# A change to a kernel

A Trainium2 kernel in raw Bass. Each change is traced through the code before it is run; then its result is given, and at the end why.

## The inputs

The reference program's inputs, by name, type and shape:

~~~text
x: float32 [2, 512, 512]
ctx_768: float32 [2, 8192, 384]
L0_xattn_Wq: float32 [512, 512]
L0_xattn_bq: float32 [512]
L0_xattn_Wk: float32 [384, 512]
L0_xattn_bk: float32 [512]
L0_xattn_Wv: float32 [384, 512]
L0_xattn_bv: float32 [512]
L0_xattn_W1: float32 [512, 1024]
L0_xattn_b1: float32 [1024]
L0_xattn_W2: float32 [1024, 512]
L0_xattn_b2: float32 [512]
L0_attn_ln1_g: float32 [512]
L0_attn_ln1_b: float32 [512]
L0_attn_ln2_g: float32 [512]
L0_attn_ln2_b: float32 [512]
L0_attn_rms_w: float32 [512]
L0_attn_in_proj_w: float32 [512, 1024]
L0_attn_conv_w: float32 [512, 4]
L0_attn_conv_b: float32 [512]
L0_attn_x_proj_w: float32 [512, 96]
L0_attn_dt_proj_w: float32 [64, 512]
L0_attn_dt_proj_b: float32 [512]
L0_attn_A_log: float32 [512, 16]
L0_attn_D_param: float32 [512]
L0_attn_out_proj_w: float32 [512, 512]
L0_attn_ffn_w1: float32 [512, 2048]
L0_attn_ffn_b1: float32 [2048]
L0_attn_ffn_w2: float32 [2048, 512]
L0_attn_ffn_b2: float32 [512]
L0_ffn_W_fc: float32 [2048, 512]
L0_ffn_b_fc: float32 [2048]
L0_ffn_A_fc: float32 [16, 512]
L0_ffn_B_fc: float32 [2048, 16]
L0_ffn_W_proj: float32 [512, 2048]
L0_ffn_b_proj: float32 [512]
L0_ffn_A_proj: float32 [16, 2048]
L0_ffn_B_proj: float32 [512, 16]
~~~

## The kernel

This version passes the check below. Parts that the changes do not touch are left out, as marked.

~~~python
from contextlib import ExitStack
import numpy as np
import concourse.bass as bass
from concourse import mybir
P = 128
F32 = mybir.dt.float32
F32R = mybir.dt.float32r
ALU = mybir.AluOpType
ACT = mybir.ActivationFunctionType
AX = mybir.AxisListType
NB = 2
NTOK = 512
NT = NTOK // P
D = 512
KD = D // P
SEQ = 8192
CD = 384
KC = CD // P
NH = 16
HD = D // NH
HG = P // HD
NG = NH // HG
CH = 1024
NCH = SEQ // CH
MT = CH // P
BLK = CH // 512
SCALE = 1.0 / float(np.sqrt(HD))
HE = HD + 1
SROWS = 3 * HD + 2
F1 = 2 * D
F2 = 4 * D
# ... lines 32 to 39 left out
Q_PARTS = 4
# ... lines 41 to 43 left out
NGB = NCH * NG
NGT = NB * NGB
UPG = HG * MT
UNITS = NGT * UPG
A_UNITS = NT * BLK
A_AHEAD = UPG + 9
WORK_BANKS = 2
S_BANK = 2
S_BANKS = 3
DEN_BANK = 5
O_BANK = 6
SIDE_BANK = 7
# ... lines 56 to 68 stand in the diff
NSUM = 4
RUNS = NGT * MT // NSUM
# ... lines 71 to 85 stand in the diff
    if u + A_AHEAD < NGT * HG * A_UNITS:
        items.append(("A", u + A_AHEAD))
    if u % UPG == M_STEP and u // UPG + 1 < NGT:
        items.append(("M", u // UPG + 1))
    if i >= T_LAG and (i - T_LAG) % UPG < 2 and (i - T_LAG) // UPG < NGT:
        items.append((("T", "D")[(i - T_LAG) % UPG], (i - T_LAG) // UPG))
    return items
def side_at(i):
# ... lines 94 to 108 stand in the diff
    n = SIDE_POS[x]
# ... lines 110 to 116 stand in the diff
    _seen[side_bank(_x)] = _x
FREED = {x: sum(y[0] == x[0] for y in list(SIDE_POS)[:n + 1]) for x, n in SIDE_POS.items()}
S_STEP = 2
# ... lines 120 to 122 left out
PAIRS = NB * S_ALL
# ... lines 124 to 146 left out
def stage(b, name):
    n = {"ln_q_T": NT, "q": KD, "att_T": NT, "xw1": F1 // P, "xw2": NT, "rms_T": NT, "xz": 2 * KD, "dbc": 1,
# ... lines 149 to 153 left out
SEGMENTS = [
    ((2, 3, 4, 5), stage(0, "ln_q_T") + stage(0, "q") + stage(1, "ln_q_T") + stage(1, "q")),
# ... lines 156 to 167 left out
for _banks, _units in SEGMENTS:
    for _n, _x in enumerate(_units):
        _k = _banks[_n % len(_banks)]
        UNIT_BANK[_x], UNIT_NTH[_x] = _k, _used[_k]
        _used[_k] += 1
        if _x[1] != "ssm":
            _signalled[_k] += 1
            READY_AT[_x] = _signalled[_k]
K = 1024
def emit(nc, t_in, out):
    with ExitStack() as ctx:
        def sem(name):
            return ctx.enter_context(nc.semaphore(name))
# ... lines 181 to 186 stand in the diff
        s_eps = sem("s_eps")
        s_negA = sem("s_negA")
        s_mhalf = sem("s_mhalf")
        s_small = sem("s_small")
        s_qw = [[sem(f"s_qw{i}{j}") for j in range(Q_PARTS)] for i in range(2)]
        s_absmax = sem("s_absmax")
# ... lines 193 to 199 stand in the diff
        s_x = sem("s_x")
        s_wq = sem("s_wq")
        s_var = [sem(f"s_var{b}") for b in range(NB)]
        s_std = [sem(f"s_std{b}") for b in range(NB)]
        s_ready = [sem(f"s_ready{i}") for i in range(8)]
        s_free = [sem(f"s_free{i}") for i in range(8)]
        s_norm = [sem(f"s_norm{b}") for b in range(NB)]
# ... lines 207 to 211 left out
        s_oload = [sem(f"s_oload{b}") for b in range(NB)]
        s_reset = sem("s_reset")
        s_ones = sem("s_ones")
        s_zero = sem("s_zero")
        s_ctx = [sem(f"s_ctx{i}") for i in range(2)]
        s_work = sem("s_work")
        s_wfree = sem("s_wfree")
        s_side = sem("s_side")
        s_kfree = sem("s_kfree")
        s_vfree = sem("s_vfree")
# ... lines 222 to 231 left out
        s_xr = [sem(f"s_xr{b}") for b in range(NB)]
        s_sb = sem("s_sb")
        s_exp = sem("s_exp")
        s_pv = sem("s_pv")
# ... lines 236 to 259 left out
        ps = ctx.enter_context(nc.psum_tensor("ps", [P, 8, 512], F32))
        ident = sb("ident", [P, P])
        ones = sb("ones", [P, HD])
        cols = sb("cols", [P, 96])
        stats = [sb(f"stats{b}", [P, NT, 6]) for b in range(NB)]
        mv = [sb(f"mv{b}", [P, NT, 2]) for b in range(NB)]
        std = [sb(f"std{b}", [P, NT]) for b in range(NB)]
        msq = [sb(f"msq{b}", [P, NT]) for b in range(NB)]
# ... lines 268 to 271 left out
        at = 0
        for n, k in (("bq", KD), ("bk", KD), ("b1", F1 // P), ("conv_w", KD * TAPS), ("conv_b", KD),
                     ("dt_b", KD), ("Dp", KD), ("ffn_b1", F2 // P), ("b_fc", F2 // P), ("eps", 1)):
            COL[n] = (at, k)
            at += k
        def col(n, i=0):
            return cols[:, COL[n][0] + i:COL[n][0] + i + 1]
# ... lines 279 to 294 stand in the diff
        xq = sb("xq", [P, NT, D], c=qscope)
        xqT = sb("xqT", [P, KD, NTOK], c=qscope)
        QH = sb("QH", [P, KD, NTOK], F32R, qscope)
        QL = sb("QL", [P, KD, NTOK], F32R, qscope)
        qscope.close()
        pf = sb("pf", [P, P_SLOTS, HG * NTOK], c=att)
        psum = sb("psum", [P, 2, HG * NTOK], c=att)
        ot = sb("ot", [P, NTOK], c=att)
        dt_ = sb("dt_", [P, NTOK], c=att)
        pm = sb("pm", [P, HG * NT, BLK], c=att)
        mc = sb("mc", [P, HG * NT], c=att)
        mn = sb("mn", [P, HG * NT], c=att)
        dm = sb("dm", [P, HG * NT], c=att)
        nm = sb("nm", [P, HG * NT], c=att)
        al = sb("al", [P, HG * NT], c=att)
        Th = sb("Th", [HG * NT, P], F32R, att)
        Tl = sb("Tl", [HG * NT, P], F32R, att)
        att.close()
        def place(name, at, shape, dt=F32):
            with ExitStack() as c:
                if at:
                    sb("below_" + name, [P, at], mybir.dt.uint8, c)
                return sb(name, shape, dt, c)
        def pair(name, at, shape, dt=F32):
            return [place(f"{name}{b}", at + 8 * K * b, shape, dt) for b in range(NB)]
        x_res = pair("x_res", 0, [P, NT, D])
        tn = pair("tn", 16 * K, [P, NT, D])
        dx = pair("dx", 16 * K, [P, KD, NTOK])
        tTl = pair("tTl", 16 * K, [P, KD, NTOK], F32R)
        tT = pair("tT", 32 * K, [P, KD, NTOK])
        hr = pair("hr", 32 * K, [P, NT, D])
        delta = pair("delta", 32 * K, [P, KD, NTOK])
        tTh = pair("tTh", 32 * K, [P, KD, NTOK], F32R)
        xa = pair("xa", 48 * K, [P, NT, D])
# ... lines 329 to 370 left out
        def proj_weights(f):
            return qB[f // (F2 // P // 2)][:, f % (F2 // P // 2) * D:(f % (F2 // P // 2) + 1) * D]
        block = ctx.enter_context(nc.Block())
        def barrier(eng, n):
            eng.drain().then_inc(s_bar, 1)
            eng.wait_ge(s_bar, 5 * (n + 1))
        def unit_ready(eng, w):
            eng.wait_ge(s_ready[UNIT_BANK[w]], READY_AT[w])
        def unit_free(eng, w):
            eng.wait_ge(s_free[UNIT_BANK[w]], UNIT_NTH[w] + 1)
        def unit_emptied(eng, w):
            eng.wait_ge(s_free[UNIT_BANK[w]], UNIT_NTH[w] + 2)
        def convolved(eng, b):
            if b == 0:
                eng.wait_ge(s_xc, KD)
            else:
                unit_emptied(eng, (b, "conv", KD - 1))
        def piece_loaded(eng, n):
            eng.wait_ge(s_ring[n % RING], 16 * (n // RING + 1))
        def piece_used(eng, n):
            b, p = divmod(n, PER_BATCH)
            if p < PIECES_1:
                unit_ready(eng, (b, "ffn1", PIECE * p + PIECE - 1))
            elif p < PER_BATCH - 1:
                eng.wait_ge(s_piece, b * (PIECES_1 - 1) + p - PIECES_1 + 1)
            else:
                unit_ready(eng, (b, "ffn2", NT - 1))
        def work_count(x):
            return WORK_POS[x] + 1
        def work_bank(x):
            return ps[:, WORK_POS[x] % WORK_BANKS, :]
        def side_count(x):
            return SIDE_POS[x] + 1
        def side_freed(eng, x):
# ... lines 405 to 410 stand in the diff
            sp.dma_start(negA[:], t_in["A_log"].rearrange("(k p) n -> p k n", p=P)).then_inc(s_small, 16)
            def load_x(b):
                sp.dma_start(xin[:], t_in["x"][b:b + 1].rearrange("b (t p) d -> p (b t) d", p=P)
                             ).then_inc(s_x, 16)
            def load_context(c, i):
                half = slice(i * CH // 2, (i + 1) * CH // 2)
                b, at = divmod(c * CH + i * (CH // 2), SEQ)
# ... lines 418 to 429 stand in the diff
                unit_emptied(sp, (0, "q", g))
                for j in range(HG):
                    hi = QH[j * HD:(j + 1) * HD, g, :].bitcast(F32)
                    lo = QL[j * HD:(j + 1) * HD, g, :].bitcast(F32)
                    for r, src in enumerate((hi, hi, lo)):
                        sp.dma_start(qs[r * HD:(r + 1) * HD, g * HG + j, :].bitcast(F32), src
                                     ).then_inc(s_qs[g], 16)
            def next_queries(g):
                sp.wait_ge(s_sb, UPG * (NGB - NG + g + 1))
                for j in range(HG):
                    hi, lo = (q_rows[a, j * HD:(j + 1) * HD, g, :] for a in range(2))
                    for r, src in enumerate((hi, hi, lo)):
                        sp.dma_start(qs[r * HD:(r + 1) * HD, g * HG + j, :].bitcast(F32), src
                                     ).then_inc(s_qs[g], 16)
            def save_out(b, g):
                r = slice(g * HG * NT, (g + 1) * HG * NT)
                sp.wait_ge(s_wfree, work_count(("D", b * NGB + NGB - NG + g)) + WORK_BANKS)
                sp.dma_start(o_rows[b, :, r, :], Oacc[:, r, :]).then_inc(s_osave, 16)
            def stack_keys(g):
                side_freed(sp, ("K", g, 1))
                for j in range(HG):
# ... lines 451 to 457 stand in the diff
                for r, src in enumerate((Th, Tl)):
                    sp.dma_start(qs[3 * HD + r:3 * HD + r + 1, g % NG * HG:(g % NG + 1) * HG, :]
                                 .rearrange("o j n -> o (j n)").bitcast(F32), src[:].bitcast(F32)
                                 ).then_inc(s_mrow[g % NG], 16)
            for g in range(2):
                stack_keys(g)
            max_rows(0)
            for g in range(NG):
# ... lines 466 to 488 stand in the diff
            barrier(sp, 0)
            def load_out(b):
                sp.dma_start(oin[b][:], o_rows[b]).then_inc(s_oload[b], 16)
            def load_residual(b):
                sp.dma_start(x_res[b][:], t_in["x"][b:b + 1].rearrange("b (t p) d -> p (b t) d", p=P)
                             ).then_inc(s_xr[b], 16)
            load_out(0)
            sp.dma_start(m1b[:, 4:5, :], t_in["m1b"][:, 4:5, :]).then_inc(s_w["bv"], 16)
            for i in range(2):
                sp.dma_start(xw1[:, i, :, :], t_in["W1"][:, i * F1 // 2:(i + 1) * F1 // 2]
                             .rearrange("(k p) n -> p k n", p=P)).then_inc(s_w["w1"], 16)
            load_out(1)
            sp.dma_start(xw2[:], t_in["W2"].rearrange("(k p) n -> p k n", p=P)).then_inc(s_w["w2"], 16)
            load_residual(0)
            sp.dma_start(m1b[:, 0:4, :], t_in["m1b"][:, 0:4, :]).then_inc(s_w["m1b"], 16)
            sp.dma_start(w_in[:], t_in["in_proj"].rearrange("(k p) n -> p k n", p=P)).then_inc(s_w["in"], 16)
            sp.dma_start(w_x[:], t_in["x_proj"].rearrange("(k p) n -> p k n", p=P)).then_inc(s_w["m2s"], 16)
            sp.dma_start(w_dt[:], t_in["dt_proj"]).then_inc(s_w["m2s"], 16)
            load_residual(1)
            sp.dma_start(m3b[:], t_in["m3b"][:, 0:2, :]).then_inc(s_w["m3b"], 16)
            sp.dma_start(row[:].unsqueeze(1), t_in["m3b"][:, 2:3, :]).then_inc(s_w["row"], 16)
# ... lines 510 to 549 left out
            def load_integers(i, dst, parts):
# ... lines 551 to 553 left out
                src = t_in[name].rearrange("(k p) n -> p k n", p=P)
                for at, part in enumerate(parts):
                    sp.dma_start(dst[:, at * n:(at + 1) * n].rearrange("p (k n) -> p k n", k=k),
                                 src[:, part * k:(part + 1) * k, :]).then_inc(s_qw[i][part], 16)
# ... lines 558 to 561 left out
            for name, dst in (("A_fcT", lAf), ("A_projT", lAp)):
                sp.dma_start(dst[:], t_in[name].rearrange("(k p) n -> p k n", p=P)).then_inc(s_w["lora"], 16)
            for name, dst in (("B_fcT", lBf), ("B_projT", lBp)):
                sp.dma_start(dst[:], t_in[name]).then_inc(s_w["lora"], 16)
# ... lines 566 to 574 left out
            sp.dma_start(row[:].unsqueeze(1), t_in["m3b"][:, 3:4, :]).then_inc(s_w["row"], 16)
            for b in range(NB):
# ... lines 577 to 579 left out
            sp.wait_ge(s_out, NB * NT * 16)
        @block.gpsimd
        def _(pool):
            pool.memset(ident[:], 0.0).then_inc(s_ident, 1)
            pool.wait_ge(s_ident, 1)
            pool.affine_select(out=ident[:], in_=ident[:], compare_op=ALU.not_equal, fill=1.0, base=0,
                               pattern=[[-1, P]], channel_multiplier=1).then_inc(s_ident, 1)
            pool.memset(Oacc[:], 0.0).then_inc(s_zero, 1)
# ... lines 588 to 594 stand in the diff
                pool.wait_ge(s_alpha, of + 1)
                if of >= NG:
                    pool.wait_ge(s_wfree, work_count(("D", of - NG)) + WORK_BANKS)
                if of // NG == NCH:
                    pool.wait_ge(s_osave, (of % NG + 1) * 16)
                r = slice(of % NG * HG * NT, (of % NG + 1) * HG * NT)
# ... lines 601 to 603 left out
            for run in range(RUNS):
                if run * NSUM % MT == 0:
                    rescale(run * NSUM // MT)
# ... lines 607 to 621 left out
        def _(dve):
# ... lines 623 to 649 left out
            def normalise(b, t, n, src, dst, gain=None, shift=None, rms=False, signal=None):
                mean, root = mv[b][:, t, 0:1], std[b][:, t:t + 1]
# ... lines 652 to 656 left out
                else:
                    last = dve.tensor_scalar(dst[:, t, :], src[:, t, :], mean, root, ALU.subtract,
                                             ALU.mult)
                    if gain is not None:
                        link(last)
                        link(dve.tensor_tensor(dst[:, t, :], dst[:, t, :], gain, ALU.mult))
                        last = dve.tensor_tensor(dst[:, t, :], dst[:, t, :], shift, ALU.add)
                if signal is not None:
# ... lines 665 to 667 left out
            def turned(b, stage, dst):
                for t in range(NT):
                    unit_ready(dve, (b, stage, t))
                    w = (b, stage, t)
                    empties(dve.tensor_copy(dst[:, :, t * P:(t + 1) * P],
# ... lines 673 to 675 left out
            def normalised(b):
                dve.wait_ge(s_x, b * 16 + 16)
                if b > 0:
                    unit_emptied(dve, (b - 1, "ln_q_T", NT - 1))
                for t in range(NT + 1):
                    if t < NT:
                        ahead = spread_of(b, t, xin)
                    if t > 0:
                        normalise(b, t - 1, before, xin, xq, signal=s_norm[b])
                    before = ahead
            def queries(b):
                for g in range(KD):
# ... lines 688 to 690 left out
                        dve.wait_ge(s_qs[g], 16 * 3 * HG)
                    dve.tensor_scalar(QH[:, g, :], bank(w), col("bq", g), None, ALU.add
                                      ).then_inc(s_qsplit, 1)
# ... lines 694 to 702 stand in the diff
                dve.scalar_tensor_tensor(KL[:, part], ps[:, side_bank(x), :], col("bk", x[1] % NG),
                                         KH[:, part].bitcast(F32), ALU.add, ALU.subtract
                                         ).then_inc(s_kfree, 1)
            def empty(x):
                dve.wait_ge(s_work, work_count(x))
                src = work_bank(x)
                if x[0] == "A":
                    of, n = divmod(x[1], HG * A_UNITS)
                    dve.tensor_reduce(pm[:, n // BLK, n % BLK:n % BLK + 1], src, AX.X, ALU.max
                                      ).then_inc(s_wfree, 1)
                    if n == HG * A_UNITS - 1:
                        new_max(x, of)
                elif x[0] == "M":
# ... lines 716 to 718 left out
                    dve.tensor_tensor(Tl[:], rows, Th[:].bitcast(F32), ALU.subtract
                                      ).then_inc(s_wfree, 1)
                else:
                    g = x[1] % NG
                    o = Oacc[:, g * HG * NT:(g + 1) * HG * NT, :].rearrange("p (j t) e -> p j t e", j=HG)
                    if x[0] == "T":
                        dve.wait_ge(s_resc, x[1] + 1)
                        o = o[:, :, :, 0:HD]
                        parts = src.rearrange("p (t j d) -> p j t d", t=NT, j=HG)
                    else:
                        o = o[:, :, :, HD]
                        parts = src.rearrange("p (t j d) -> p j t d", t=NT, j=HG)[:, :, :, 0]
                    dve.tensor_tensor(o, o, parts, ALU.add).then_inc(s_wfree, 1)
            def new_max(x, of):
                n_fin = of * 3
# ... lines 734 to 736 left out
                g = of % NG
                r = slice(g * HG * NT, (g + 1) * HG * NT)
# ... lines 739 to 742 left out
                dve.tensor_tensor(dm[:], m_run[:, r], mn[:], ALU.subtract).then_inc(s_dm, 1)
                dve.wait_ge(s_dm, of + 1)
                fin_link(dve.tensor_copy(m_run[:, r], mn[:]), 3)
                if of // NG == NCH - 1:
                    dve.memset(m_run[:, r], LOWEST).then_inc(s_reset, 1)
                    dve.wait_ge(s_reset, g + 1)
            for nth, (x, pieces) in enumerate(LEAD_IN):
                if nth == 2:
                    queries(0)
                    unit_emptied(dve, (0, "q", KD - 1))
                if nth == 6:
                    turned(1, "ln_q_T", xqT)
# ... lines 755 to 766 stand in the diff
            def attended(b):
                dve.wait_ge(s_oload[b], 16)
                link(dve.reciprocal(rden[:].unsqueeze(2), oin[b][:, :, HD:HE]))
                if b == 0:
                    dve.wait_ge(s_w["bv"], 16)
                for t in range(NT):
                    o = oin[b][:].rearrange("p (h t) e -> p h t e", t=NT)[:, :, t, 0:HD]
                    r = rden[:].rearrange("p (h t) -> p h t", t=NT)[:, :, t:t + 1]
                    link(dve.tensor_tensor(tn[b][:, t, :].rearrange("p (h d) -> p h d", h=NH), o,
                                           r.broadcast_to([P, NH, HD]), ALU.mult))
                    dve.tensor_tensor(tn[b][:, t, :], tn[b][:, t, :], m1b[:, 4, :], ALU.add).then_inc(s_norm[b], 1)
            var_of = {}
            def half_norm(b, h):
                k, second = divmod(h, 2)
# ... lines 781 to 928 left out
            def split_lora(src, dst):
                hi, lo = dst[:, :, 0, 0, :], dst[:, :, 0, 1, :]
# ... lines 931 to 934 left out
            def largest(i, srcs):
                n = KD * F2 // Q_PARTS
                for part in range(Q_PARTS):
                    src, at = srcs[part * len(srcs) // Q_PARTS], part % (Q_PARTS // len(srcs))
                    dve.wait_ge(s_qw[i][part], 16)
# ... lines 940 to 988 left out
            def halved(b):
                for t in range(NT):
# ... lines 991 to 993 left out
                    hi, lo = (x[b][:, :, t * P:(t + 1) * P] for x in (tTh, tTl))
                    link(dve.tensor_copy(hi, src))
                    empties(dve.tensor_tensor(lo, src, hi.bitcast(F32), ALU.subtract), w)
            def split_hid(b, f):
                unit_emptied(dve, (b, "fc", f))
                link(dve.tensor_copy(hidH[:, f, :], hid(f)))
                dve.tensor_tensor(hidL(f), hid(f), hidH[:, f, :].bitcast(F32), ALU.subtract).then_inc(s_hsplit, 1)
# ... lines 1001 to 1048 left out
        def _(act):
# ... lines 1050 to 1054 left out
            roots = [0] * NB
            def root(b, t):
                roots[b] += 1
                act.wait_ge(s_var[b], roots[b])
# ... lines 1059 to 1067 stand in the diff
                    act.wait_ge(s_resc, of)
                act.activation(al[:], dm[:], ACT.Exp, scale=SCALE).then_inc(s_alpha, 1)
            def take_side(x):
                act.wait_ge(s_side, side_count(x))
                src = ps[:, side_bank(x), :]
                if x[0] == "K":
                    if x[1] > 0:
                        keys_stacked(act, x[1] - 1)
# ... lines 1076 to 1083 stand in the diff
                if j == 0 and tile >= P_SLOTS:
                    old = tile - P_SLOTS
                    act.wait_ge(s_pv, (old + 1))
                    act.wait_ge(s_sum, old // NSUM * ADDS + max(old % NSUM, 1))
                act.activation(pf[:, tile % P_SLOTS, j * NTOK:(j + 1) * NTOK], ps[:, S_BANK + u % S_BANKS, :],
                               ACT.Exp, scale=SCALE).then_inc(s_exp, 1)
            def take_out(of):
                act.wait_ge(s_pv, MT * (of + 1))
                act.copy(ot[:], ps[:, O_BANK, :]).then_inc(s_ot, 1)
            def take_sums(of):
# ... lines 1094 to 1110 stand in the diff
                    take_sums(i // UPG - 1)
                for x in work_at(i):
                    if x[0] == "M":
# ... lines 1114 to 1120 left out
            def turned(b, stage, dst):
                for t in range(NT):
                    w = (b, stage, t)
                    unit_ready(act, w)
                    act.copy(dst[:, :, t * P:(t + 1) * P], bank(w).rearrange("p (k n) -> p k n", k=KD)
# ... lines 1126 to 1132 left out
            def inner(f):
                w = (1, "xz", f)
                unit_ready(act, w)
                act.copy(xip[:, f, TAPS:TAPS + NTOK], bank(w)).then_inc(s_free[UNIT_BANK[w]], 1)
# ... lines 1137 to 1141 left out
            def take_dbc(b):
# ... lines 1143 to 1145 left out
                act.copy(dbc[:], bank(w)[0:RK + 2 * NS, :]).then_inc(s_free[UNIT_BANK[w]], 1)
# ... lines 1147 to 1180 left out
            def beside(j):
# ... lines 1182 to 1187 left out
                if j == TURN_1 + 1:
                    act.wait_ge(s_hr, NB)
# ... lines 1190 to 1241 left out
            for f in range(F2 // P):
                fed(1, f)
                if f < NT:
                    root(0, f)
            for f in range(F2 // P):
                gelu(0, f)
            for t in range(NT):
                root(1, t)
# ... lines 1250 to 1252 left out
        def _(pe):
            pe.wait_ge(s_ident, 2)
            pe.wait_ge(s_small, 32)
            def turn(b, stage, src, base):
                for t in range(NT):
                    w = (b, stage, t)
                    pe.wait_ge(s_norm[b], base + t + 1)
                    unit_free(pe, w)
                    for f in range(KD):
                        last = pe.transpose(bank(w)[:, f * P:(f + 1) * P], src[:, t, f * P:(f + 1) * P],
                                            ident[:])
                    last.then_inc(s_ready[UNIT_BANK[w]], 1)
            def turned(b, stage):
                unit_emptied(pe, (b, stage, NT - 1))
            def product(w, pairs):
                unit_free(pe, w)
                for i, (lhsT, rhs) in enumerate(pairs):
# ... lines 1270 to 1273 left out
            def fill_side(x, pieces):
                dst = ps[:, side_bank(x), :]
                g, i = x[1] % NG, x[2]
# ... lines 1277 to 1295 stand in the diff
                dst = work_bank(x)
                if x[0] == "A":
                    of, n = divmod(x[1], HG * A_UNITS)
                    j, (t, i) = n // A_UNITS, divmod(n % A_UNITS, BLK)
                    h = of % NG * HG + j
                    if n == 0:
# ... lines 1302 to 1308 stand in the diff
                elif x[0] == "T":
                    pe.wait_ge(s_ot, x[1] + 1)
                    for t in range(NT):
                        last = pe.transpose(dst[:, t * P:(t + 1) * P], ot[:, t * P:(t + 1) * P], ident[:])
                else:
                    pe.wait_ge(s_dt, x[1] + 1)
                    for t in range(NT):
                        last = pe.transpose(dst[:, t * P:(t + 1) * P], dt_[:, t * P:(t + 1) * P], ident[:])
                last.then_inc(s_work, 1)
            def scores(u):
                g, n = divmod(u, UPG)
                m, j = divmod(n, HG)
                h = g % NG * HG + j
                if n == 0:
# ... lines 1323 to 1337 stand in the diff
            def sums(run):
                g, r = divmod(run, MT // NSUM)
                if r == 0 and g > 0:
                    pe.wait_ge(s_dt, g)
                pe.wait_ge(s_sum, (run + 1) * ADDS)
                for j in range(HG):
                    last = pe.matmul(ps[j * HD:(j + 1) * HD, DEN_BANK, :], ones[:],
                                     psum[:, run % 2, j * NTOK:(j + 1) * NTOK], start=(r == 0),
                                     stop=(r == MT // NSUM - 1))
                last.then_inc(s_den, 1)
            def burst(n):
                if n < BURSTS:
                    for tile in range(BURST * n, BURST * (n + 1)):
                        values(tile)
                run, rest = divmod(BURST * n, NSUM)
# ... lines 1353 to 1370 stand in the diff
                    fill_side(x, pieces)
            for g in range(KD):
                unit_emptied(pe, (1, "q", g))
            for u in range(SB_AHEAD):
                scores(u)
            fill_side(*LEAD_PIECES)
            for i in range(STEPS):
                if i + SB_AHEAD < UNITS:
# ... lines 1379 to 1381 left out
                    scores(i + SB_AHEAD)
# ... lines 1383 to 1567 left out
def kernel(**inputs):
# ... lines 1569 to 1600 left out
    arrays, t_in = {}, {}
    for name, a in data.items():
        a = _np.ascontiguousarray(a)
        arrays[f"in_{name}"] = a
        t_in[name] = nc.dram_tensor(f"in_{name}", a.shape, _mybir.dt.from_np(a.dtype), kind="ExternalInput").ap()
# ... lines 1606 to 1609 left out
~~~

## The check

Each version is built for the chip and then run in the instruction-level simulator with its race detector on. The run must end, and the outputs must be finite and agree with the reference within bounds. A version can fail by a data race, a semaphore race, a deadlock, NaN or inf, wrong values, a read of memory that it has not written, or a refusal by the build. The simulator fills memory that was never written with NaN and refuses most reads of bytes that still belong to an earlier tile. The race detector takes semaphore waits and drains, with what follows from them, as order. Queue order serves between TensorE's matmuls and transposes, except in the row-tile case below; on another engine it does not order a compute instruction's write after an earlier compute instruction's read, whatever the distance. It also counts as data races, when nothing orders them, two engines on one PSUM bank and 32-partition quadrant, reads included; two matmuls from different row tiles of one tiling mode into one bank and quadrant; and two Pool instructions in which different Q7 cores both read or both write the same 16 partitions, the cores being counted from each operand's start partition. A wait on an engine's compute instruction covers its earlier compute instructions. Most reads of SBUF or PSUM bytes last written under another tensor's name are refused, padding included.

## Change 1, to the kernel above

~~~diff
--- before.py
+++ after.py
@@ -56,13 +56,19 @@
 SB_AHEAD = 2
 M_STEP = UPG - 6
 T_LAG = UPG + 12
-SIDE_UNITS = [("K", 0), ("K", 1), ("V", 0), ("V", 1)]
+SIDE_UNITS = [("K", 0), ("V", 0), ("K", 1), ("V", 1)]
 SIDE_AHEAD = 2
 SIDE_SPAN = UPG // len(SIDE_UNITS)
 SIDE_STEPS = SIDE_SPAN - 1
-SIDE_EARLY = 5
-PIECES = 4 * KC
-PIECES_AT = [range(r * PIECES // SIDE_STEPS, (r + 1) * PIECES // SIDE_STEPS) for r in range(SIDE_STEPS)]
+SIDE_EARLY = 13
+TERMS = 3 * KC
+VM = 2
+PIECES = {"K": TERMS, "V": VM * TERMS}
+PIECES_AT = {kind: [range(r * n // SIDE_STEPS, (r + 1) * n // SIDE_STEPS) for r in range(SIDE_STEPS)]
+             for kind, n in PIECES.items()}
+KS = 3
+SPLIT_AT = {"hi": {34: [(0, 0), (0, 1)], 42: [(0, 2)], 58: [(1, 0), (1, 1)], 60: [(1, 2)]},
+            "lo": {42: [(0, 0)], 50: [(0, 1), (0, 2)], 66: [(1, 0), (1, 1)], 68: [(1, 2)]}}
 P_SLOTS = 4
 BURST = 2
 BURSTS = NGT * MT // BURST
@@ -71,15 +77,17 @@
 ADDS = NSUM - 1
 STEPS = (NGT - 1) * UPG + T_LAG + 2
 def lead_in():
-    side = [(kind, g, i) for kind, g in (("K", 0), ("V", 0), ("V", 1), ("K", 1)) for i in range(2)]
+    side = [(kind, g, i) for kind, g in (("K", 0), ("V", 0), ("V", 1), ("K", 1)) for i in range(2)] + [("K", 2, 0)]
     a = [("A", n) for n in range(A_AHEAD + SB_AHEAD)]
     first = HG * A_UNITS + 4
     work = a[:first] + [("M", 0)] + a[first:]
-    order = [(x, range(PIECES)) for x in side[:6]]
+    order = [(x, range(PIECES[x[0]])) for x in side[:6]]
     for n, x in enumerate(work):
         order.append((x, None))
-        if n < 2 * PIECES:
-            order.append((side[6 + n // PIECES], range(n % PIECES, n % PIECES + 1)))
+        if n < 2 * TERMS:
+            order.append((side[6 + n // TERMS], range(n % TERMS, n % TERMS + 1)))
+        elif first - 2 <= n < first - 2 + TERMS:
+            order.append((side[8], range(n - first + 2, n - first + 3)))
     return side, work, order
 def work_at(i):
     u, items = i + SB_AHEAD, []
@@ -94,15 +102,22 @@
     n, r = divmod(i + SB_AHEAD + SIDE_EARLY, SIDE_SPAN)
     g, n = divmod(n, len(SIDE_UNITS))
     if g + SIDE_AHEAD < NGT and r < SIDE_STEPS:
-        return (SIDE_UNITS[n][0], g + SIDE_AHEAD, SIDE_UNITS[n][1]), PIECES_AT[r]
+        return (SIDE_UNITS[n][0], g + SIDE_AHEAD, SIDE_UNITS[n][1]), PIECES_AT[SIDE_UNITS[n][0]][r]
     return None
+def last_piece(x, pieces):
+    return pieces[-1] == PIECES[x[0]] - 1
+def splits_at(part, i):
+    u = i + SB_AHEAD
+    c = u // (NG * UPG) + 1
+    return [(c, h, f) for h, f in SPLIT_AT[part].get(u % (NG * UPG), []) if c < NB * NCH]
 LEAD_SIDE, LEAD_WORK, LEAD_IN = lead_in()
-LEAD_PIECES = ("K", SIDE_AHEAD, 0), range(PIECES)
+LEAD_PIECES = ("V", SIDE_AHEAD, 0), range(PIECES["V"])
 WORK_POS, SIDE_POS = {}, {}
 for _x in LEAD_WORK + [x for i in range(STEPS) for x in work_at(i)]:
     WORK_POS[_x] = len(WORK_POS)
 for _x in LEAD_SIDE + [(k, g, i) for g in range(SIDE_AHEAD, NGT) for k, i in SIDE_UNITS]:
-    SIDE_POS[_x] = len(SIDE_POS)
+    if _x not in SIDE_POS:
+        SIDE_POS[_x] = len(SIDE_POS)
 WORK_N, SIDE_N = len(WORK_POS), len(SIDE_POS)
 assert WORK_N % WORK_BANKS == 0
 def side_bank(x):
@@ -110,7 +125,7 @@
     return (O_BANK, SIDE_BANK)[n % 2] if n < len(LEAD_SIDE) else SIDE_BANK
 def side_ends(i):
     part = side_at(i)
-    return part[0] if part and part[1][-1] == PIECES - 1 else None
+    return part[0] if part and last_piece(*part) else None
 BEFORE_IN_BANK, _seen = {}, {}
 for _x in SIDE_POS:
     BEFORE_IN_BANK[_x] = _seen.get(side_bank(_x))
@@ -181,6 +196,7 @@
         def sb(name, shape, dt=F32, c=ctx):
             return c.enter_context(nc.sbuf_tensor(name, shape, dt))
         q_rows = nc.dram_tensor("q_rows", (2, P, KD, NTOK), F32, kind="Internal").ap()
+        wk_rows = nc.dram_tensor("wk_rows", (NG, P, 2, KC, P), F32, kind="Internal").ap()
         o_rows = nc.dram_tensor("o_rows", (NB, P, NH * NT, HE), F32, kind="Internal").ap()
         bc_rows = nc.dram_tensor("bc_rows", (NB, 2, NS * NTOK), F32, kind="Internal").ap()
         s_ident = sem("s_ident")
@@ -193,7 +209,15 @@
         s_allmax = sem("s_allmax")
         s_quant = sem("s_quant")
         s_hsplit = sem("s_hsplit")
-        s_wkv = sem("s_wkv")
+        s_wk = sem("s_wk")
+        s_wv = sem("s_wv")
+        s_whi = sem("s_whi")
+        s_wlo = sem("s_wlo")
+        s_wsave = sem("s_wsave")
+        s_wkg = sem("s_wkg")
+        s_ones2 = sem("s_ones2")
+        s_chi = [sem(f"s_chi{i}") for i in range(2)]
+        s_clo = [sem(f"s_clo{i}") for i in range(2)]
         s_vch = sem("s_vch")
         s_pre = sem("s_pre")
         s_bar = sem("s_bar")
@@ -279,16 +303,28 @@
         def bank(w):
             return ps[:, UNIT_BANK[w], :]
         att = ExitStack()
-        Wk = sb("Wk", [P, KC, D], c=att)
-        Wv = sb("Wv", [P, KC, D], c=att)
+        Wkg = sb("Wkg", [P, 2, KC, P], F32R, att)
+        Wvh = sb("Wvh", [P, KC, D], F32R, att)
+        with ExitStack() as c:
+            Wv = sb("Wv", [P, KC, D], c=c)
+        Wvl = sb("Wvl", [P, KC, D], F32R, att)
         qs = sb("qs", [P, NH, NTOK], F32R, att)
         Oacc = sb("Oacc", [P, NH * NT, HE], c=att)
         m_run = sb("m_run", [P, NH * NT], c=att)
-        ks = sb("ks", [P, NH, CH], F32R, att)
+        with ExitStack() as c:
+            sb("first_keys", [P, (KS - 1) * HG, CH], F32R, c)
+            Wkh = sb("Wkh", [P, KC, D], F32R, c)
+            with ExitStack() as lo:
+                Wk = sb("Wk", [P, KC, D], c=lo)
+            Wkl = sb("Wkl", [P, KC, D], F32R, c)
+        ks = sb("ks", [P, KS * HG, CH], F32R, att)
         KH = sb("KH", [P, CH], F32R, att)
         KL = sb("KL", [P, CH], F32R, att)
-        cT = sb("cT", [P, KC, CH], c=att)
-        V = sb("V", [P, NG, MT * HG, HD], c=att)
+        cTh = sb("cTh", [P, KC, CH], F32R, att)
+        with ExitStack() as c:
+            cT = sb("cT", [P, KC, CH], c=c)
+        cTl = sb("cTl", [P, KC, CH], F32R, att)
+        V = sb("V", [P, 2, MT, 2 * HG * HD], c=att)
         qscope = ExitStack()
         Wq = sb("Wq", [P, KD, D], c=qscope)
         xin = sb("xin", [P, NT, D], c=qscope)
@@ -405,6 +441,11 @@
             eng.wait_ge({"K": s_kfree, "V": s_vfree}[x[0]], FREED[x])
         def keys_stacked(eng, g):
             eng.wait_ge(s_ks[g % NG], (g // NG + 1) * (48 * HG))
+        def keys_of(g, j):
+            return g % KS * HG + j
+        def context_split(eng, x, f):
+            half = x[2] if x[0] == "K" else x[1] % 2
+            eng.wait_ge(s_clo[half], x[1] // NG * KC + f + 1)
         @block.sync
         def _(sp):
             sp.dma_start(cols[:, 0:COL["eps"][0]], t_in["cols"]).then_inc(s_small, 16)
@@ -418,12 +459,11 @@
                 sp.dma_start(cT[:, :, half], t_in["ctxT"][b:b + 1, :, at:at + CH // 2]
                              .rearrange("b (k p) m -> p (b k) m", p=P)).then_inc(s_ctx[i], 16)
             load_x(0)
-            for name, dst in (("Wk", Wk[:]), ("Wv", Wv[:])):
-                sp.dma_start(dst, t_in[name].rearrange("(k p) n -> p k n", p=P)).then_inc(s_wkv, 16)
-                if name == "Wk":
-                    for i in range(2):
-                        load_context(0, i)
-                    sp.dma_start(Wq[:], t_in["Wq"].rearrange("(k p) n -> p k n", p=P)).then_inc(s_wq, 16)
+            sp.dma_start(Wk[:], t_in["Wk"].rearrange("(k p) n -> p k n", p=P)).then_inc(s_wk, 16)
+            for i in range(2):
+                load_context(0, i)
+            sp.dma_start(Wq[:], t_in["Wq"].rearrange("(k p) n -> p k n", p=P)).then_inc(s_wq, 16)
+            sp.dma_start(Wv[:], t_in["Wv"].rearrange("(k p) n -> p k n", p=P)).then_inc(s_wv, 16)
             sp.wait_ge(s_norm[0], NT)
             load_x(1)
             for g in range(NG):
@@ -451,7 +491,7 @@
                     hi = KH[j * HD:(j + 1) * HD, :].bitcast(F32)
                     lo = KL[j * HD:(j + 1) * HD, :].bitcast(F32)
                     for r, src in enumerate((hi, lo, hi)):
-                        sp.dma_start(ks[r * HD:(r + 1) * HD, g % NG * HG + j, :].bitcast(F32), src
+                        sp.dma_start(ks[r * HD:(r + 1) * HD, keys_of(g, j), :].bitcast(F32), src
                                      ).then_inc(s_ks[g % NG], 16)
             def max_rows(g):
                 sp.wait_ge(s_wfree, work_count(("M", g)) + WORK_BANKS)
@@ -466,23 +506,34 @@
                 unit_emptied(sp, (1, "q", g))
             for a, src in enumerate((QH, QL)):
                 sp.dma_start(q_rows[a], src[:].bitcast(F32)).then_inc(s_qsave, 16)
+            sp.wait_ge(s_wlo, 1)
+            for a, src in enumerate((Wkh, Wkl)):
+                for g in range(NG):
+                    sp.dma_start(wk_rows[g, :, a], src[:, :, g * P:(g + 1) * P].bitcast(F32)).then_inc(s_wsave, 16)
             sp.wait_ge(s_qsave, 32)
+            sp.wait_ge(s_wsave, 2 * NG * 16)
             for g in range(NGT):
-                more = g % NG == 1 and g // NG + 1 < NB * NCH
+                more = g // NG + 1 < NB * NCH
                 if NGB - NG < g <= NGB:
                     next_queries(g - NGB + NG - 1)
                 if NGB - NG + 2 <= g < NGB + 2:
                     save_out(0, g - NGB + NG - 2)
                 if g + SIDE_AHEAD < NGT:
                     stack_keys(g + SIDE_AHEAD)
-                if more:
-                    sp.wait_ge(s_side, side_count(("V", g + 2, 0)))
+                if g == 0:
+                    sp.wait_ge(s_ones, KS)
+                    sp.dma_start(ks[3 * HD:SROWS, (KS - 1) * HG:KS * HG, :].bitcast(F32),
+                                 ks[3 * HD:SROWS, 0:HG, :].bitcast(F32)).then_inc(s_ones2, 16)
+                if g + SIDE_AHEAD + 1 < NGT:
+                    sp.dma_start(Wkg[:].bitcast(F32), wk_rows[(g + SIDE_AHEAD + 1) % NG]).then_inc(s_wkg, 16)
+                if g % NG == 0 and more:
+                    sp.wait_ge(s_side, side_count(("K", g + 3, 0)))
                     load_context(g // NG + 1, 0)
+                if g % NG == 1 and more:
+                    sp.wait_ge(s_side, side_count(("V", g + 2, 1)))
+                    load_context(g // NG + 1, 1)
                 if g + 1 < NGT:
                     max_rows(g + 1)
-                if more:
-                    sp.wait_ge(s_side, side_count(("V", g + 2, 1)))
-                    load_context(g // NG + 1, 1)
             for g in range(NG):
                 save_out(1, g)
             sp.wait_ge(s_osave, 2 * NG * 16)
@@ -588,7 +639,7 @@
             pool.wait_ge(s_zero, 1)
             pool.memset(ones[:], 1.0).then_inc(s_ones, 1)
             pool.wait_ge(s_ones, 1)
-            for g in range(NG):
+            for g in range(KS - 1):
                 pool.memset(ks[3 * HD:SROWS, g * HG:(g + 1) * HG, :].bitcast(F32), 1.0).then_inc(s_ones, 1)
                 pool.wait_ge(s_ones, g + 2)
             def rescale(of):
@@ -694,9 +745,23 @@
                     dve.wait_ge(s_qsplit, b * NG + (g + 1))
                     dve.scalar_tensor_tensor(QL[:, g, :], bank(w), col("bq", g), QH[:, g, :].bitcast(F32),
                                              ALU.add, ALU.subtract).then_inc(s_free[UNIT_BANK[w]], 1)
+            def low_context(c, i, f):
+                part = slice(i * CH // 2, (i + 1) * CH // 2)
+                dve.wait_ge(s_chi[i], c * KC + f + 1)
+                dve.tensor_tensor(cTl[:, f, part], cT[:, f, part], cTh[:, f, part].bitcast(F32),
+                                  ALU.subtract).then_inc(s_clo[i], 1)
+            def low_weights(n, lo, whole, hi):
+                dve.wait_ge(s_whi, n + 1)
+                dve.tensor_tensor(lo[:], whole[:], hi[:].bitcast(F32), ALU.subtract).then_inc(s_wlo, 1)
             normalised(0)
+            low_weights(0, Wkl, Wk, Wkh)
+            for f in range(KC):
+                low_context(0, 0, f)
             turned(0, "ln_q_T", xqT)
+            for f in range(KC):
+                low_context(0, 1, f)
             normalised(1)
+            low_weights(1, Wvl, Wv, Wvh)
             def low_keys(x):
                 dve.wait_ge(s_kvh, FREED[x])
                 part = slice(x[2] * 512, (x[2] + 1) * 512)
@@ -755,12 +820,14 @@
                     queries(1)
                 if pieces is None:
                     empty(x)
-                elif x[0] == "K" and pieces[-1] == PIECES - 1:
+                elif x[0] == "K" and last_piece(x, pieces):
                     low_keys(x)
             for i in range(STEPS):
                 x_low = side_ends(i - 1)
                 for x in work_at(i):
                     empty(x)
+                for part in splits_at("lo", i):
+                    low_context(*part)
                 if x_low and x_low[0] == "K":
                     low_keys(x_low)
             barrier(dve, 0)
@@ -1059,9 +1126,21 @@
                 act.activation(std[b][:, t:t + 1], msq[b][:, t:t + 1], ACT.Sqrt, bias=col("eps")
                                ).then_inc(s_std[b], 1)
             act.wait_ge(s_eps, 1)
-            for b in range(NB):
-                for t in range(NT):
-                    root(b, t)
+            def high_context(c, i, f):
+                part = slice(i * CH // 2, (i + 1) * CH // 2)
+                act.wait_ge(s_ctx[i], 16 * (c + 1))
+                act.copy(cTh[:, f, part], cT[:, f, part]).then_inc(s_chi[i], 1)
+            for t in range(NT):
+                root(0, t)
+            act.wait_ge(s_wk, 16)
+            act.copy(Wkh[:], Wk[:]).then_inc(s_whi, 1)
+            for i in range(2):
+                for f in range(KC):
+                    high_context(0, i, f)
+            for t in range(NT):
+                root(1, t)
+            act.wait_ge(s_wv, 16)
+            act.copy(Wvh[:], Wv[:]).then_inc(s_whi, 1)
             def shrink(of):
                 act.wait_ge(s_dm, of + 1)
                 if of > 0:
@@ -1076,8 +1155,11 @@
                     act.activation(KH[:, x[2] * 512:(x[2] + 1) * 512], src, ACT.Identity,
                                    bias=col("bk", x[1] % NG)).then_inc(s_kvh, 1)
                 else:
-                    v = V[:, x[1] % NG, x[2] * 16:(x[2] + 1) * 16, :]
-                    act.copy(v.rearrange("p m d -> p (m d)"), src).then_inc(s_vfree, 1)
+                    pair, q = x[1] // 2, x[1] % 2 * 2 + x[2]
+                    if q == 0 and pair >= 2:
+                        act.wait_ge(s_pv, MT * (2 * pair - 2))
+                    act.copy(V[:, pair % 2, q * VM:(q + 1) * VM, :].rearrange("p m d -> p (m d)"), src
+                             ).then_inc(s_vfree, 1)
             def probabilities(u):
                 act.wait_ge(s_sb, (u + 1))
                 tile, j = divmod(u, HG)
@@ -1094,17 +1176,22 @@
                 act.wait_ge(s_den, MT // NSUM * (of + 1))
                 act.copy(dt_[:], ps[:, DEN_BANK, :]).then_inc(s_dt, 1)
             for x, pieces in LEAD_IN:
-                if pieces is not None and pieces[-1] == PIECES - 1:
+                if pieces is not None and last_piece(x, pieces):
                     take_side(x)
             shrink(0)
             act.wait_ge(s_qsave, 32)
             for u in range(SB_AHEAD):
                 probabilities(u)
             for i in range(STEPS):
-                if side_ends(i - 1):
-                    take_side(side_ends(i - 1))
+                side = side_ends(i - 1)
+                if side and side[0] == "K":
+                    take_side(side)
                 if i + SB_AHEAD < UNITS:
                     probabilities(i + SB_AHEAD)
+                if side and side[0] == "V":
+                    take_side(side)
+                for part in splits_at("hi", i):
+                    high_context(*part)
                 if i % UPG == 1 and 1 <= i // UPG <= NGT:
                     take_out(i // UPG - 1)
                 if i % UPG == BURST * HG + 1 and 1 <= i // UPG <= NGT:
@@ -1277,19 +1364,30 @@
                 if pieces[0] == 0:
                     if BEFORE_IN_BANK[x]:
                         side_freed(pe, BEFORE_IN_BANK[x])
-                    pe.wait_ge(s_ctx[i], (x[1] // NG + 1) * 16)
                     if x in LEAD_SIDE:
-                        pe.wait_ge(s_wkv, 32 if x[0] == "V" else 16)
+                        pe.wait_ge(s_wlo, 2 if x[0] == "V" else 1)
+                    if x[0] == "K" and x[1] > SIDE_AHEAD:
+                        pe.wait_ge(s_wkg, (x[1] - SIDE_AHEAD) * 16)
                 for n in pieces:
-                    m, f = divmod(n, KC)
-                    tokens = slice((4 * i + m) * P, (4 * i + m + 1) * P)
+                    m, n = divmod(n, TERMS)
+                    f, term = divmod(n, 3)
                     if x[0] == "K":
-                        last = pe.matmul(dst[:, m * P:(m + 1) * P], Wk[:, f, g * P:(g + 1) * P],
-                                         cT[:, f, tokens], start=(f == 0), stop=(f == KC - 1))
+                        if term == 0:
+                            context_split(pe, x, f)
+                        w = [a[:, f, g * P:(g + 1) * P] if x[1] <= SIDE_AHEAD else Wkg[:, n, f, :]
+                             for n, a in enumerate((Wkh, Wkl))]
+                        half = slice(i * CH // 2, (i + 1) * CH // 2)
+                        last = pe.matmul(dst, w[term == 2], (cTh, cTl)[term == 1][:, f, half], start=(n == 0),
+                                         stop=(n == TERMS - 1))
                     else:
-                        last = pe.matmul(dst[:, m * P:(m + 1) * P], cT[:, f, tokens],
-                                         Wv[:, f, g * P:(g + 1) * P], start=(f == 0), stop=(f == KC - 1))
-                if pieces[-1] == PIECES - 1:
+                        if m == 0 and n == 0:
+                            context_split(pe, x, KC - 1)
+                        t = VM * (x[1] % 2 * 2 + i) + m
+                        pair = slice(g // 2 * 2 * P, (g // 2 + 1) * 2 * P)
+                        last = pe.matmul(dst[:, m * 2 * P:(m + 1) * 2 * P],
+                                         (cTh, cTl)[term == 2][:, f, t * P:(t + 1) * P],
+                                         (Wvh, Wvl)[term == 1][:, f, pair], start=(n == 0), stop=(n == TERMS - 1))
+                if last_piece(x, pieces):
                     last.then_inc(s_side, 1)
             def fill(x):
                 pe.wait_ge(s_wfree, work_count(x))
@@ -1302,7 +1400,7 @@
                         keys_stacked(pe, of)
                         pe.wait_ge(s_qs[of % NG], (of // NGB + 1) * (48 * HG))
                     last = pe.matmul(dst, qs[0:3 * HD, h, t * P:(t + 1) * P],
-                                     ks[0:3 * HD, h, i * 512:(i + 1) * 512], start=True, stop=True)
+                                     ks[0:3 * HD, keys_of(of, j), i * 512:(i + 1) * 512], start=True, stop=True)
                 elif x[0] == "M":
                     pe.wait_ge(s_nm, x[1] + 1)
                     last = pe.transpose(dst[0:HG * NT, 0:P], nm[:], ident[:])
@@ -1323,15 +1421,20 @@
                     pe.wait_ge(s_mrow[g % NG], (g // NG + 1) * 32)
                 if u >= S_BANKS:
                     pe.wait_ge(s_exp, (u - S_BANKS + 1))
-                pe.matmul(ps[:, S_BANK + u % S_BANKS, :], ks[0:SROWS, h, m * P:(m + 1) * P],
+                if u == UPG * (KS - 1):
+                    pe.wait_ge(s_ones2, 16)
+                pe.matmul(ps[:, S_BANK + u % S_BANKS, :], ks[0:SROWS, keys_of(g, j), m * P:(m + 1) * P],
                           qs[0:SROWS, h, :], start=True, stop=True).then_inc(s_sb, 1)
             def values(tile):
                 g, m = divmod(tile, MT)
                 if m == 0 and g > 0:
                     pe.wait_ge(s_ot, g)
+                if tile == 0:
+                    side_freed(pe, LEAD_SIDE[-1])
                 pe.wait_ge(s_exp, HG * (tile + 1))
                 for j in range(HG):
-                    last = pe.matmul(ps[j * HD:(j + 1) * HD, O_BANK, :], V[:, g % NG, m * HG + j, :],
+                    at = (g % 2 * HG + j) * HD
+                    last = pe.matmul(ps[j * HD:(j + 1) * HD, O_BANK, :], V[:, g // 2 % 2, m, at:at + HD],
                                      pf[:, tile % P_SLOTS, j * NTOK:(j + 1) * NTOK],
                                      start=(m == 0), stop=(m == MT - 1))
                 last.then_inc(s_pv, 1)
@@ -1353,18 +1456,20 @@
                 if n > 0 and rest == 0:
                     sums(run - 1)
             def queries(b):
-                turn(b, "ln_q_T", xq, 0)
+                if b > 0:
+                    turn(b, "ln_q_T", xq, 0)
                 turned(b, "ln_q_T")
                 pe.wait_ge(s_wq, 16)
                 for g in range(KD):
                     product((b, "q", g), [(Wq[:, f, g * P:(g + 1) * P], xqT[:, f, :]) for f in range(KD)])
+            turn(0, "ln_q_T", xq, 0)
             for nth, (x, pieces) in enumerate(LEAD_IN):
                 if nth == 2:
                     queries(0)
                 if nth == 6:
                     queries(1)
                 if x == LEAD_WORK[0]:
-                    pe.wait_ge(s_ones, 1 + NG)
+                    pe.wait_ge(s_ones, KS)
                 if pieces is None:
                     fill(x)
                 else:
~~~

### Trace

1. Hunks in order.
- Constants: SIDE_UNITS order K0,V0,K1,V1; SIDE_EARLY 13; TERMS 12; PIECES K 12, V 24; KS 3; SPLIT_AT.
- lead_in: ninth side unit ("K",2,0); LEAD_PIECES becomes ("V",2,0).
- Semaphores s_wk, s_wv, s_whi, s_wlo, s_wsave, s_wkg, s_ones2, s_chi, s_clo; DRAM wk_rows.
- SBUF: Wkg, Wvh, Wv over Wvl, Wk over Wkl inside the third ks slot, cT over cTl, V of two pair slots.
- SP: weight saves, Wkg loads, context loads, ones row copy.
- Pool: ones rows for 2 slots. DVE: low halves. ACT: high halves, V copy moved. PE: split products, slot indices.

2. Side schedule. UPG = HG*MT = 4*8 = 32, SIDE_SPAN 8, SIDE_STEPS 7. side_at(i): divmod(i+2+13, 8). At i=0: n=1, r=7, returns None; i=1: n=2, r=0 gives ("K",2,1). Units n=0 (K,2,0) and n=1 (V,2,0) precede the loop, and they are exactly the ninth lead unit and LEAD_PIECES. With u=i+2, the unit n of group g+2 starts at u = 32g+8n-13. SIDE_POS skips the duplicate (K,2,0); order stays K20, V20, K21, V21. Bank of position 8: n%2 = 0 gives O_BANK; later units use SIDE_BANK. SIDE_N stays 4*NGT, since V,2,0 takes position 9.

3. Does O_BANK collide? (K,2,0) sits in bank 6, and values(0) writes bank 6. `if tile == 0: side_freed(pe, LEAD_SIDE[-1])` waits s_kfree FREED = 5 K units. ACT read precedes DVE's read through s_kvh. Position 6 (K,1,0) is the earlier bank-6 user, and BEFORE_IN_BANK waits for it. Closed.

4. K pieces in the lead-in: work index n<24 for K1,*, then first-2 .. first+9, where first = HG*A_UNITS+4 = 4*8+4 = 36. So 34..45 (A_AHEAD+SB_AHEAD = 43, plus M gives 44 items, indices 0..43).

The ninth unit needs work indices n = 34 through 45. A_UNITS = NT*BLK = 4*2 = 8. A_AHEAD = 32+9 = 41, plus 2 is 43. `work = a[:36] + [M] + a[36:]` has 44 entries, indices 0..43. Pieces n-34 therefore run 0..9 only, against TERMS-1 = 11.

5. Is that count right? CH=1024, BLK=CH//512=2; NTOK=512, NT=4; A_UNITS=8. HG = P//HD, with HD = 512/16 = 32, so HG=4, MT=8, UPG=32. A_AHEAD is printed `UPG + 9` = 41 and SB_AHEAD 2. `for n, x in enumerate(work)` and `elif first - 2 <= n < first - 2 + TERMS`. `first = HG * A_UNITS + 4` = 36. The range is 34..45, while len(work)=44. Pieces 10 and 11 of ("K",2,0) are never ordered by these lines. work_at must be checked for agreement: it appends ("A", u+A_AHEAD) with u=i+2, so at i=0 the A index is 43, matching a = 0..42. The count 43 stands.

6. What follows from pieces 0..9? In fill_side, `last_piece(x, pieces)` needs pieces[-1] == 11. It is never met in LEAD_IN for (K,2,0), and side_at never returns (K,2,0), because n=0 of g=0 would need i = -15..-8. So s_side never gets that increment, ACT's take_side and DVE's low_keys never run for it, and s_kfree lacks one.
- PE next: fill_side(("V",2,0)) in bank 7 has predecessor position 7 (K,1,1), whose wait is on K frees: FREED=4, met. It increments s_side to 9.
- PE then reaches values(0) within a burst: side_freed waits s_kfree >= 5. The fifth K free would have to come from ("K",2,1), at steps 1..7. Its own filling starts with side_freed(("V",2,0)), FREED = 5 V units.

7. Does ACT take V,2,0? Its LEAD_PIECES handling: side_ends(i-1) at i=0 gives side_at(-1), divmod(14,8) = (1,6), which is n=1, V,2,0 with r=6, PIECES_AT["V"][6] ending at 23. So take_side(V,2,0) occurs at i=0. It waits s_side >= SIDE_POS+1 = 10, while s_side is 8+1 = 9. For (K,2,1), PE waits s_vfree >= 5, which needs that take_side. PE fill_side(K,2,1) blocks at i=1 and never increments s_side, so ACT waits for 10 for ever.

8. Could the sum be rescued by the lead side count? LEAD_SIDE has 9 units, positions 0..8. Increments from LEAD_IN: six whole units (K and V), then (K,1,0) over n 0..11 and (K,1,1) over 12..23, making 8. The ninth's last piece is absent. The question is whether the loop `order` extends beyond work: the printed hunk shows no line after `elif ...` but `return side, work, order`. It does not.

The `M` entry is in the enumeration and already counted. WORK_N parity is unaffected. One more test of NT: `NTOK // P` = 512/128 = 4; `MT = CH // P` = 8; `BLK = CH // 512` = 2. The first-2 start is 34, and 44-34 = 10 pieces. The deficiency of two is confirmed.

9. Remaining places, briefly.
- stack_keys(2) writes it after the wait for 2*NG*16 = 128 on s_wsave; PE reads of Wkh for (K,2,*) end before side_freed(("K",2,1)). Ordered.
- Wk under Wkl: the DVE subtraction reads and writes the same addresses elementwise, the same form as cT under cTl. Wkl is written under its own name before PE waits s_wlo.
- Wkg load at g=0 fetches group 3 after stack_keys(2); (K,3,0) waits s_wkg 16. The single buffer is reloaded only after (K,g+2,1) is freed. Closed.
- V pair slot: units of pair 2 wait s_pv >= MT*2 = 16, meaning groups 0 and 1 are read. Closed.
- Ones rows of slot 2: `s_ones2` waited at u = 64. SP writes them after s_ones >= 3, met by one plus two memsets. Closed.
- PSUM: V units use 2*256 columns, K units 512; each fits one bank.
- The gaps SPLIT_AT 34..68 all fall below NG*UPG = 128 and pair hi before lo.

10. Weighing. The slot reuse and overlays are ordered by printed waits. The lead-in ends two pieces short of ("K",2,0), so s_side stops at 9 while ACT at step 0 asks for 10, and PE at step 1 asks for a V free that only ACT can give. This is certain on every schedule and precedes any output. Engines further on, DVE and SP, starve behind it. The forecast is a hang.

Verdict before the run: it deadlocks (chance of passing: 4 in 100).

### Result

The version passed the check. It also gave the right result on a Trainium2 chip.

## Why change 1 passed

A near version deadlocked:

~~~text
DeadlockException: Deadlock detected!
simulate(): machine quiescent with 26 timeline(s) still parked — deadlock:
  core 0 I-10598: parked on SemWait { wait: SyncWait { sync_type: semaphore, id: 172, ant_name: Some("s_side"), wait_mode: sem_ge_imm, wait_value: Some(10), wait_reg: None }, receive_overhead_ns: 8 }
  core 0 I-1498: parked on SemWait { wait: SyncWait { sync_type: semaphore, id: 194, ant_name: Some("s_exp"), wait_mode: sem_ge_imm, wait_value: Some(8), wait_reg: None }, receive_overhead_ns: 35 }
[cut]
~~~

From that version to this one:

~~~diff
--- before.py
+++ after.py
@@ -87,6 +87,6 @@
         if n < 2 * TERMS:
             order.append((side[6 + n // TERMS], range(n % TERMS, n % TERMS + 1)))
-        elif first < n <= first + TERMS:
-            order.append((side[8], range(n - first - 1, n - first)))
+        elif first - 2 <= n < first - 2 + TERMS:
+            order.append((side[8], range(n - first + 2, n - first + 3)))
     return side, work, order
 def work_at(i):
~~~

The fragile place is the lead-in's ninth side unit, `("K", 2, 0)`. Its pieces are spread over the work items, and nothing after the lead-in issues them.

`KC = CD // P` is 3, so `TERMS = 3 * KC` is 9. The list has 43 A items plus one M, indices 0 to 43, and `first` is 36. The line `elif first - 2 <= n < first - 2 + TERMS` takes n = 34 to 42 and issues pieces 0 to 8. `last_piece` is met at index 42, so `s_side` reaches 9. `LEAD_PIECES` makes it 10, which ACT needs at step 0 for `("V", 2, 0)`.

In the near version, `first < n <= first + TERMS` asks for 37 to 45. The list ends at 43, so only pieces 0 to 6 are issued. The increment for `("K", 2, 0)` is missing and `s_side` stops at 9. The message shows a wait for `s_side` at 10, which is ACT's `take_side(("V", 2, 0))`. ACT has then issued at most three exponentials, so the parked `s_exp` wait for 8 is likely a follower; the message does not name its engine. The deciding counts come from the code, and the message confirms the missing increment.

The trace in hindsight. Step 1 is the false step: it wrote "TERMS 12; PIECES K 12, V 24". It assumed `KC` was 4 like `KD`. The printed `CD = 384` and `KC = CD // P` give 3, hence `TERMS` 9 and `PIECES` 9 and 18.

Step 4 carried the error into "34 through 45" and a last piece of 11. The real range is 34 to 42, inside the 44 entries. Step 5 rechecked `NT`, `MT` and `BLK` but never `TERMS`, and step 8 repeated "The deficiency of two is confirmed". Step 6 wrongly held that `last_piece` needs piece 11 and is never met for (K,2,0), and that the `V` unit brings `s_side` only to 9. Step 8 put (K,1,1) on n = 12 to 23 instead of 9 to 17, and wrongly called the ninth unit's last piece absent. Step 7's range ends at 17, not 23, and its `s_side` count of 9 should be 10. The hang named in steps 6 to 10 is absent from this version, though the same chain describes the near one. The other counts in step 9 for `s_wsave`, `s_pv` and `s_ones2` hold.

To carry over. When a schedule spreads a unit's pieces over the indices of a finite list, derive the piece count from its base constants, then check that the last selected index lies inside the list, because the semaphore increment hangs on the last piece.
